# A change to a kernel

A Trainium2 kernel in raw Bass. Each change is traced through the code before it is run; then its result is given, and at the end why.

## The inputs

From the reference program:

~~~python
kernel_name = 'mk_xattn_ffn_d1_seqx_r8_e438d3'
~~~

The reference program's inputs, by name, type and shape:

~~~text
x: float32 [64, 64, 128]
ctx_1024: float32 [64, 64, 128]
mask_BxS2_ff1: float32 [64, 64]
L0_xattn_Wq: float32 [128, 128]
L0_xattn_bq: float32 [128]
L0_xattn_Wk: float32 [128, 128]
L0_xattn_bk: float32 [128]
L0_xattn_Wv: float32 [128, 128]
L0_xattn_bv: float32 [128]
L0_xattn_Wo: float32 [128, 128]
L0_xattn_bo: float32 [128]
L0_ffn_gate_w: float32 [128, 8]
L0_ffn_c_fc: float32 [8, 128, 512]
L0_ffn_fc_bias: float32 [8, 1, 512]
L0_ffn_c_proj: float32 [8, 512, 128]
L0_ffn_proj_bias: float32 [8, 1, 128]
~~~

## The kernel

This version passes the check below. Parts that the changes do not touch are left out, as marked.

~~~python
from contextlib import ExitStack
import concourse.bass as bass
import numpy as np
from concourse import mybir
F32 = mybir.dt.float32
F32R = mybir.dt.float32r
BF16 = mybir.dt.bfloat16
I32 = mybir.dt.int32
U32 = mybir.dt.uint32
ALU = mybir.AluOpType
ACT = mybir.ActivationFunctionType
AX = mybir.AxisListType
P = 128
TG = 4
NOWHERE = 1.0e6
EPS = 1e-5
def wait_before(engine, sem, value, met):
    if not isinstance(value, int):
        value = engine.compute_val(value)
    engine.wait_ge(met, 1)
    engine.wait_ge(sem, value)
def wait_later(engine, sem, value):
    if not isinstance(value, int) or value > 0:
        engine.wait_ge(sem, value)
class Chain:
    def __init__(self, engine, sem, per, turn):
        self.engine, self.sem, self.per, self.base, self.k = engine, sem, per, turn * per, 0
    def step(self, instruction):
        self.k += 1
        instruction.then_inc(self.sem, 1)
        self.engine.wait_ge(self.sem, self.base + self.k)
    def mark(self, instruction):
        self.k += 1
        instruction.then_inc(self.sem, 1)
    def end(self):
        assert self.k == self.per, (self.k, self.per)
def xattn_moe(nc, x, ctx_in, mask, wq, bq, wk, bk, wv, bv, wo, bo, gate_w, c_fc, fc_bias, c_proj, proj_bias, out):
    B, S, D = x.shape
    E, _, HID = c_fc.shape
    N = B * S
    H, DH = 16, D // 16
    PAIRS = H // 2
    GROUPS = N // (TG * P)
    TILES = N // P
    BG = TG * P // S
    TOK = TG * P
    CAP = int(1.25 * N * 2 / E)
    J = CAP // P
    HC = HID // P
    LINE = 2 * N
    ROW = D + 3
    SCALE = float(np.float32(1.0) / np.sqrt(np.float32(DH)))
    LOOPS = (GROUPS - 2) // 2
    assert S == 64 and D == P and CAP == J * P and GROUPS % 2 == 0 and E == 8
    x_v = x.rearrange("b s d -> (b s) d").rearrange("(t p) d -> p t d", p=P)
    ctx_v = ctx_in.rearrange("b s d -> (b s) d").rearrange("(t p) d -> p t d", p=P)
    out_v = out.rearrange("b s d -> (b s) d").rearrange("(t p) d -> p t d", p=P)
    lines = nc.dram_tensor("lines", [E * LINE, ROW], F32, kind="Internal").ap()
    lines_fill = lines.rearrange("(e l) r -> e l r", e=E)[:, N:N + CAP, :].rearrange("e (p j) r -> p e (j r)", p=P)
    out_rows = out.rearrange("b s d -> (b s) d")
    with ExitStack() as stack:
        def sb(name, shape, dt=F32):
            return stack.enter_context(nc.sbuf_tensor(name, shape, dt))
        def sem(name):
            return stack.enter_context(nc.semaphore(name))
        bank = [stack.enter_context(nc.psum_tensor(f"bank{i}", [P, 512], F32)) for i in range(8)]
        score_bank, pt_bank, r_bank, o_bank, misc_a, misc_b = bank[0:2], bank[2], bank[3], bank[4:6], bank[6], bank[7]
        ident = sb("ident", [P, P])
        mask_rows = sb("mask_rows", [P, B, S], BF16)
        three_ones = sb("three_ones", [P, P], BF16)
        before = sb("before", [P, P], BF16)
        all_ones = sb("all_ones", [P, P], BF16)
        iota8 = sb("iota8", [P, E])
        sign = sb("sign", [P, 2, E])
        number = sb("number", [P, TILES])
        slot = sb("slot", [P, J])
# ... lines 77 to 118 left out
        row = [sb(f"row{i}", [P, TG, ROW]) for i in range(2)]
        rows_at = [sb(f"rows_at{i}", [P, TG, 2], I32) for i in range(2)]
        stats2 = sb("stats2", [P, TG, 6])
        aggr2 = sb("aggr2", [P, TG, 2])
        rstd2 = sb("rstd2", [P, 4, TG])
        x2T = sb("x2T", [P, TOK])
        logits = sb("logits", [P, TG, E])
        best = sb("best", [P, TG, 8])
        best_at = sb("best_at", [P, TG, 8], U32)
        chosen = sb("chosen", [P, TG, 2, E], BF16)
        signed = sb("signed", [P, TG, 2, E], BF16)
        gap = sb("gap", [P, 3, TG])
        place = sb("place", [P, TG, 2, E])
        place_f = sb("place_f", [P, TG, 2])
        start_i = sb("start_i", [P, E], I32)
        n_first = sb("n_first", [P, E])
        n_all = sb("n_all", [P, E])
        first_f = sb("first_f", [P, E])
        xs = [sb(f"xs{i}", [P, J, ROW]) for i in range(2)]
        fc_s = [sb(f"fc_s{i}", [P, HID]) for i in range(2)]
        pj_s = [sb(f"pj_s{i}", [P, HC, D]) for i in range(2)]
        xsT = [[sb(f"xsT{i}_{part}", [P, CAP], F32R) for part in ("high", "low")] for i in range(2)]
        fc_r = [[sb(f"fc_r{i}_{part}", [P, HID], F32R) for part in ("high", "low")] for i in range(2)]
        hT = sb("hT", [P, HC, CAP])
        y_s = [k_blk[0][:, 0:3, :].rearrange("p a b -> p (a b)")[:, 0:CAP].rearrange("p (j d) -> p j d", d=D),
               k_blk[0][:, 4:7, :].rearrange("p a b -> p (a b)")[:, 0:CAP].rearrange("p (j d) -> p j d", d=D)]
        y_at = [sb(f"y_at{i}", [P, J], I32) for i in range(2)]
        slot_w = [sb(f"slot_w{i}", [P, J]) for i in range(2)]
        slot_t = sb("slot_t", [P, 4, J])
        fill = xs[0]
        names = """bo_loaded gate_loaded w_loaded wk_loaded small_loaded x_loaded0 x_loaded ctx_loaded0 ctx_loaded1 k_placed0 k_placed1 mask_placed stats_done ones_made
            consts_made fill_made filled setup v_bias_done out_bias_done heads_made inverted ln1_step rstd1_half rstd1_done rstd2_half centred
            xn_done xT_done cT_done k_done q_done v_done attn_done x2T_done logits_done ranks_done bias_done ffn_loaded keys_cleared0 keys_cleared1 values_cleared
            xT_copied cT_copied k_copied q_copied v_copied x2T_copied biased
            scores_done top_done shifted exp_done sum_step recip_done probsT_done probsT_copied
            heads_done recipT_copied o_scaled o_joined res_done ln2_step rstd2_done row_done
            route_step chosen_done gap_exp place_step scattered0 scattered1
            window_step start_done xs_loaded0 xs_loaded1 fc_loaded0 fc_loaded1 pj_loaded0 pj_loaded1
            xsT_done xsT_step xsT_split fc_step fc_split up_done gelu_done down_done slot_step y_done y_step y_scattered0 y_scattered1
            stored""".split()
        s = {n: sem(n) for n in names}
        x_loaded0, ln1_step = s["x_loaded0"], s["ln1_step"]
        ctx_loaded, k_placed = [s["ctx_loaded0"], s["ctx_loaded1"]], [s["k_placed0"], s["k_placed1"]]
        scattered, xs_loaded = [s["scattered0"], s["scattered1"]], [s["xs_loaded0"], s["xs_loaded1"]]
        fc_loaded, pj_loaded = [s["fc_loaded0"], s["fc_loaded1"]], [s["pj_loaded0"], s["pj_loaded1"]]
        piece_loaded = [sem(f"piece_loaded{i}") for i in range(2)]
        y_scattered = [s["y_scattered0"], s["y_scattered1"]]
        AHEAD = 2
        LN1_STEPS, LN2_STEPS, ROUTE_STEPS, PLACE_STEPS, WINDOW_STEPS, SLOT_STEPS = 7, 8, 11, 7, 6, 6
        MIDDLE = dict(logits=0, choose=1, exp_gap=2, cT=0, xT=1, k=1, q=2, join1=2, attn=3, v=4, ranks=2, place=3, residual=5,
                      join0=6, normalise2=6, x2T=7)
        LAST = dict(logits=0, choose=1, exp_gap=2, ranks=1, place=2, join1=1, attn=2, residual=4, normalise2=6, x2T=7,
                    join0=6)
        def groups(engine, body):
            body(0, 0, 0, True, False)
            body(1, 0, 1, False, False)
            with engine.Fori(1, GROUPS // 2 - 1) as i:
                body(2 * i, i, 0, False, False)
                body(2 * i + 1, i, 1, False, False)
            body(GROUPS - 2, GROUPS // 2 - 1, 0, False, False)
            body(GROUPS - 1, GROUPS // 2 - 1, 1, False, True)
        def experts(engine, body):
            body(0, 0, 0, False)
            body(1, 0, 1, False)
            with engine.Fori(1, E // 2 - 1) as i:
                body(2 * i, i, 0, False)
                body(2 * i + 1, i, 1, False)
            body(E - 2, E // 2 - 1, 0, False)
            body(E - 1, E // 2 - 1, 1, True)
        block = stack.enter_context(nc.Block())
        @block.sync
        def _(sp):
            def load_ctx(g, par):
                sp.dma_start(ctx_s[par][:, :, :], ctx_v[:, bass.ds(g * TG, TG), :]).then_inc(ctx_loaded[par], 16)
            def store_residual(g):
                wait_before(sp, s["res_done"], g + 1, s["consts_made"])
                sp.dma_start(out_v[:, bass.ds(g * TG, TG), :], res[:, bass.ds(g * TG, TG), :]).then_inc(s["stored"], 16)
            def place_keys(g, par):
                wait_before(sp, s["k_copied"], g + 1, s["consts_made"])
                for pair in range(PAIRS):
                    r = slice(2 * DH * pair, 2 * DH * (pair + 1))
                    sp.dma_start(k_blk[par][r, pair, :], kT[r, :]).then_inc(k_placed[par], 16)
# ... lines 201 to 215 left out
            def body(g, half, par, first, last):
                if not (last or first):
                    wait_before(sp, s["cT_done"], g, s["consts_made"])
                    load_ctx(g + 1, 1 - par)
                if not last:
                    if not first:
                        wait_before(sp, s["scores_done"], BG * g, s["consts_made"])
                    place_keys(g + 1, 1 - par)
                if not first:
                    store_residual(g - 1)
            groups(sp, body)
            store_residual(GROUPS - 1)
            def load_weights(e, par):
                sp.dma_start(fc_s[par][:, :], c_fc.rearrange("e d h -> d e h")[:, bass.ds(e, 1), :].rearrange("d e h -> d (e h)")
                             ).then_inc(fc_loaded[par], 16)
                sp.dma_start(pj_s[par][:, :, :], c_proj.rearrange("e (c p) d -> p e c d", p=P)[:, bass.ds(e, 1), :, :]
                             .rearrange("p e c d -> p (e c) d")).then_inc(pj_loaded[par], 16)
            def window_start(e):
                return sp.value_load(start_i[0:1, bass.ds(e, 1)], min_val=0, max_val=E * LINE - CAP)
            def load_window(par, start):
                sp.dma_start(xs[par][:, :, :].rearrange("p j r -> p (j r)"),
                             lines[bass.ds(start, CAP), :].rearrange("(p j) r -> p (j r)", p=P)).then_inc(xs_loaded[par], 16)
            load_weights(0, 0)
            load_weights(1, 1)
            sp.wait_ge(s["start_done"], 1)
            starts = [window_start(e) for e in range(2)]
            for par in range(2):
                sp.wait_ge(scattered[par], 16 * 2 * TG * GROUPS // 2)
            for i, (j0, j1) in enumerate(((0, 4), (4, 8), (8, J))):
                sp.dma_start(xs[0][:, j0:j1, :], lines[bass.ds(starts[0], CAP), :].rearrange("(p j) r -> p j r", p=P)[:, j0:j1, :]
                             ).then_inc(s["xs_loaded0"] if i == 2 else piece_loaded[i], 16)
            load_window(1, starts[1])
            with sp.Fori(0, E // 2 - 1) as i:
                for par in range(2):
                    e = 2 * i + par
                    wait_before(sp, s["down_done"], J * (e + 1), s["consts_made"])
                    load_weights(e + 2, par)
                    wait_before(sp, s["slot_step"], SLOT_STEPS * (e + 1), s["consts_made"])
                    wait_before(sp, s["xsT_done"], 3 * (e + 1), s["consts_made"])
                    load_window(par, window_start(e + 2))
            sp.wait_ge(s["stored"], 16 * GROUPS)
        @block.gpsimd
        def _(pool):
            pool.memset(ident[:, :], 0.0).then_inc(s["consts_made"], 1)
            pool.memset(before[:, :], 1.0).then_inc(s["consts_made"], 1)
            pool.wait_ge(s["consts_made"], 2)
            pool.affine_select(out=ident[:, :], in_=ident[:, :], compare_op=ALU.not_equal, fill=1.0, base=0,
                               pattern=[[-1, P]], channel_multiplier=1).then_inc(s["consts_made"], 1)
            pool.affine_select(out=before[:, :], in_=before[:, :], compare_op=ALU.is_gt, fill=0.0, base=0,
                               pattern=[[1, P]], channel_multiplier=-1).then_inc(s["consts_made"], 1)
            pool.memset(eps_t[:, :], EPS)
            pool.memset(minus_t[:, :], -1.0)
            pool.memset(half_t[:, :], -0.5).then_inc(s["consts_made"], 1)
            pool.wait_ge(s["consts_made"], 5)
            def rstd(variance, half, out_, n, gate, done):
                pool.tensor_tensor(half, variance, eps_t[:, 0:n], ALU.add).then_inc(s["rstd1_half"], 1)
                pool.wait_ge(s["rstd1_half"], gate)
                pool.tensor_tensor(out_, half, half_t[:, 0:n], ALU.pow).then_inc(done, 1)
            def normalise1(g, par, loop=True):
                wait_later(pool, s["xT_done"], g - 1)
                x_g = res[:, bass.ds(g * TG, TG), :]
                m, q = (a[:, bass.ds(g * TG, TG)].rearrange("p (t b) -> p t b", b=1).to_broadcast([P, TG, D]) for a in (mean1, rstd1))
                pool.tensor_tensor(xn[par][:, :, :], x_g, m, ALU.subtract).then_inc(s["centred"], 1)
                pool.wait_ge(s["centred"], g)
                pool.tensor_tensor(xn[par][:, :, :], xn[par][:, :, :], q, ALU.mult).then_inc(s["xn_done"], 1)
            def bias_residual(g, read=False):
                if not read:
                    wait_before(pool, s["centred"], g, s["consts_made"])
                r = res[:, bass.ds(g * TG, TG), :]
                pool.tensor_tensor(r, r, out_bias[:, :].rearrange("p (a d) -> p a d", a=1).to_broadcast([P, TG, D]), ALU.add).then_inc(s["biased"], 1)
            pool.memset(k_blk[0][:, :, :], 0.0).then_inc(s["keys_cleared0"], 1)
            pool.wait_ge(ln1_step, LN1_STEPS)
            rstd(ln[:, 1, 0:TG], ln[:, 2, 0:TG], ln[:, 3, 0:TG], TG, 1, s["rstd1_done"])
            for i in range(2):
                pool.memset(v_blk[i][:, :, :, :, :], 0.0).then_inc(s["values_cleared"], 1)
            pool.iota(iota8[:, :], pattern=[[1, E]], base=0, channel_multiplier=0, allow_small_or_imprecise_dtypes=True)
            pool.iota(next_row[:, :, :], pattern=[[1, 2], [LINE, E]], base=N - 1, channel_multiplier=0, allow_small_or_imprecise_dtypes=True)
            pool.iota(middle[:, :], pattern=[[LINE, E]], base=N, channel_multiplier=0, allow_small_or_imprecise_dtypes=True)
            pool.iota(number[:, :], pattern=[[P, TILES]], base=0, channel_multiplier=1, allow_small_or_imprecise_dtypes=True)
            pool.iota(slot[:, :], pattern=[[1, J]], base=0, channel_multiplier=J, allow_small_or_imprecise_dtypes=True)
            pool.memset(all_ones[:, :], 1.0)
            pool.memset(sign[:, 0, :], -1.0)
            pool.memset(sign[:, 1, :], 1.0).then_inc(s["consts_made"], 1)
            pool.wait_ge(s["setup"], 4)
            for i in range(3):
                pool.dma_start(mask_rows[i:i + 1, :, :], mask_p[:, i, :]).then_inc(s["mask_placed"], 16)
            pool.memset(k_blk[1][:, :, :], 0.0).then_inc(s["keys_cleared1"], 1)
            pool.memset(fill[:, :, :], 0.0).then_inc(s["fill_made"], 1)
            pool.wait_ge(s["fill_made"], 1)
            pool.memset(fill[:, :, D + 2:D + 3], NOWHERE).then_inc(s["fill_made"], 1)
            pool.wait_ge(ln1_step, 2 * LN1_STEPS)
            rstd(ln[:, 1, TG:TILES], ln[:, 2, TG:TILES], ln[:, 3, TG:TILES], TILES - TG, 2, s["rstd1_done"])
            pool.wait_ge(s["rstd1_done"], 2)
            normalise1(1, 1)
            def route(g, half, par, tiles=range(TG)):
                wait_before(pool, s["place_step"], PLACE_STEPS * (g + 1), s["consts_made"])
                for t in tiles:
                    for k in range(2):
                        pool.indirect_dma_start(
                            lines, bass.IndirectOffsetOnAxis(ap=rows_at[par][:, t, k:k + 1], axis=0), row[par][:, t, :], None,
                            bounds_check=E * LINE - 1, oob_is_err=False).then_inc(scattered[par], 16)
            def power2(g):
                pool.wait_ge(s["ln2_step"], LN2_STEPS * (g + 1))
                wait_later(pool, s["row_done"], g)
                pool.tensor_tensor(rstd2[:, 2, :], aggr2[:, :, 0], minus_t[:, :], ALU.mult)
                rstd(aggr2[:, :, 1], rstd2[:, 0, :], rstd2[:, 1, :], TG, g + 3, s["rstd2_half"])
                pool.wait_ge(s["rstd2_half"], g + 1)
                pool.tensor_tensor(rstd2[:, 3, :], rstd2[:, 1, :], rstd2[:, 2, :], ALU.mult).then_inc(s["rstd2_done"], 1)
            def spread(n, k):
                wait_later(pool, s["heads_done"], n - 1)
                pool.wait_ge(s["inverted"], n + 1)
                pool.tensor_tensor(recip_rows[k % 2][:, :, :, :].rearrange("p a h c -> p a (h c)"),
                                   recip[:, k % 4, :].rearrange("p (a b) -> p a b", b=1).to_broadcast([P, PAIRS, 2 * DH]),
                                   half_rows[:, :, :].rearrange("p (b h) c -> p b (h c)", b=1).to_broadcast([P, PAIRS, 2 * DH]),
                                   ALU.mult).then_inc(s["recip_done"], 1)
            def body(g, half, par, first, last):
                at = LAST if last else MIDDLE
# ... lines 333 to 372 left out
        def _(act):
            for i, b_ in enumerate((bq, bk, bv)):
                act.dma_start(cols[:, i:i + 1], b_.rearrange("(p a) -> p a", a=1)).then_inc(s["small_loaded"], 16)
            act.dma_start(mask_in[:, :], mask).then_inc(s["small_loaded"], 16)
            def copy(dst, src, done, **bias):
                act.activation(dst, src, ACT.Identity, **bias).then_inc(done, 1)
            def copy_cT(g):
                act.wait_ge(s["cT_done"], g + 1)
                wait_later(act, s["v_done"], g)
                copy(cT[:, :], misc_a[:, :], s["cT_copied"])
            def copy_xT(g):
                act.wait_ge(s["xT_done"], g + 1)
                wait_later(act, s["q_done"], g)
                copy(xT[:, :], misc_b[:, :], s["xT_copied"])
            def copy_k(g, half, par):
                act.wait_ge(s["k_done"], g + 1)
                wait_later(act, k_placed[1 - par], 16 * PAIRS * (half if par == 0 else half + 1))
                copy(kT[:, :], misc_a[:, :], s["k_copied"], bias=cols[:, 1:2])
            def copy_q(g, par):
                act.wait_ge(s["q_done"], g + 1)
                for h2 in range(2):
                    copy(q_blk[par][:, :, h2, :], misc_a[:, :].rearrange("p (b q) -> p b q", b=BG), s["q_copied"],
                         bias=q_bias[:, h2:h2 + 1], scale=q_scale[:, h2:h2 + 1])
            def copy_v(g, par):
                act.wait_ge(s["v_done"], g + 1)
                for pp in range(2):
                    r = slice(S * pp, S * (pp + 1))
                    copy(v_blk[par][r, :, :, pp, :].rearrange("k b j c -> k (b j) c"),
                         misc_a[r, :].rearrange("k (a c) -> k a c", c=2 * DH), s["v_copied"])
            def exp(n, k):
                act.wait_ge(s["shifted"], n + 1)
                act.activation(probs[k % 4][:, :, :], probs[k % 4][:, :, :], ACT.Exp).then_inc(s["exp_done"], 1)
            def copy_probsT(n, b, first):
                act.wait_ge(s["probsT_done"], n + 1)
                if not (first and b < 2):
                    act.wait_ge(s["heads_done"], n - 1)
                copy(pT[b % 2][:, :], pt_bank[:, :], s["probsT_copied"])
            def copy_recipT(quad, first):
                act.wait_ge(s["heads_done"], 4 * (quad + 1))
                if not first:
                    act.wait_ge(s["o_scaled"], quad)
                copy(rT[:, :], r_bank[:, :], s["recipT_copied"])
            def copy_x2T(g):
                act.wait_ge(s["x2T_done"], g + 1)
                wait_later(act, s["logits_done"], g)
                copy(x2T[:, :], misc_a[:, :], s["x2T_copied"])
            def normalise2(g, half, par):
                act.wait_ge(s["rstd2_done"], g + 1)
                wait_later(act, scattered[par], 16 * 2 * TG * half)
                for t in range(TG):
                    last = act.activation(row[par][:, t, 0:D], res[:, bass.ds(g * TG + t, 1), :].rearrange("p a d -> p (a d)"),
                                          ACT.Identity, bias=rstd2[:, 3, t:t + 1], scale=rstd2[:, 1, t:t + 1])
                last.then_inc(s["row_done"], 1)
            def exp_gap(g):
                act.wait_ge(s["chosen_done"], g + 1)
                act.activation(gap[:, 1, :], gap[:, 0, :], ACT.Exp).then_inc(s["gap_exp"], 1)
# ... lines 429 to 463 left out
                            copy_v(g + 1, 1 - par)
                    if not first:
                        if b == at["normalise2"]:
                            normalise2(g - 1, half if par == 1 else half - 1, 1 - par)
                        if b == at["x2T"]:
                            copy_x2T(g - 1)
            groups(act, body)
            copy_recipT(2 * GROUPS - 1, False)
            exp_gap(GROUPS - 2)
            normalise2(GROUPS - 1, GROUPS // 2 - 1, 1)
            copy_x2T(GROUPS - 1)
            exp_gap(GROUPS - 1)
            act.activation(gelu_of[:, :], half_t[:, 0:1], ACT.Gelu)
            def gelus(e, half, par, last):
                act.wait_ge(s["bias_done"], e + 1)
                for c in range(HC):
                    for i, (a, b) in enumerate(((0, 512), (512, 1024), (1024, CAP))):
                        act.wait_ge(s["up_done"], 3 * HC * e + 3 * c + i + 1)
                        act.activation(hT[:, c, a:b], bank[(3 * c + i) % 4][:, 0:b - a], ACT.Gelu,
                                       bias=fc_e[par][:, c:c + 1]).then_inc(s["gelu_done"], 1)
            experts(act, gelus)
        @block.vector
        def _(dve):
            v = nc.vector
            v.memset(mask_rows[:, :, :], 0.0).then_inc(s["setup"], 1)
            def ln1(t0, t1, turn):
                ch = Chain(dve, ln1_step, LN1_STEPS, turn)
                m, var, tmp = ln[:, 0, t0:t1], ln[:, 1, t0:t1], ln[:, 2, t0:t1]
                st = stats[:, t0:t1, :]
                ch.step(v.tensor_tensor(m, st[:, :, 1], st[:, :, 4], ALU.add))
                ch.step(v.tensor_scalar(m, m, 0.5, None, ALU.mult))
                ch.step(v.tensor_tensor(tmp, st[:, :, 1], m, ALU.subtract))
                ch.step(v.tensor_tensor(tmp, tmp, tmp, ALU.mult))
                ch.step(v.tensor_tensor(var, st[:, :, 2], st[:, :, 5], ALU.add))
                ch.step(v.tensor_scalar(var, var, 1.0 / D, None, ALU.mult))
                ch.step(v.tensor_tensor(var, var, tmp, ALU.add))
                ch.end()
            dve.wait_ge(x_loaded0, 16)
            for t in range(TG):
# ... lines 503 to 506 left out
            for t in range(TG):
                last = v.tensor_scalar(xn[0][:, t, :], res[:, t, :], mean1[:, t:t + 1], rstd1[:, t:t + 1], ALU.subtract, ALU.mult)
            last.then_inc(s["xn_done"], 1)
            dve.wait_ge(s["consts_made"], 5)
            v.reduce_sum(q_scale[:, :], ident[:, :].rearrange("p (a h d) -> p h a d", h=2, d=DH), AX.XY).then_inc(s["out_bias_done"], 1)
            dve.wait_ge(s["out_bias_done"], 1)
            v.tensor_scalar(q_scale[:, :], q_scale[:, :], SCALE, None, ALU.mult).then_inc(s["setup"], 1)
            dve.wait_ge(s["setup"], 2)
            dve.wait_ge(s["small_loaded"], 16 * 4)
            v.tensor_scalar(q_bias[:, :], q_scale[:, :], cols[:, 0:1], None, ALU.mult).then_inc(s["setup"], 1)
            mch = Chain(dve, s["window_step"], 6, 0)
            mch.step(v.tensor_scalar(mask_f[:, 0, :], mask_in[:, :], -1.0, 1.0, ALU.mult, ALU.add))
# ... lines 519 to 537 left out
            def top_of(n, k):
                dve.wait_ge(s["scores_done"], n + 1)
                sc = score_bank[k % 2][:, :].rearrange("p (a k) -> p a k", k=S)
                v.reduce_max(top[:, k % 4, :], sc, AX.X).then_inc(s["top_done"], 1)
            def shift(n, k):
                sc = score_bank[k % 2][:, :].rearrange("p (a k) -> p a k", k=S)
                wait_later(dve, s["probsT_done"], n - 3)
                dve.wait_ge(s["top_done"], n + 1)
                v.tensor_tensor(probs[k % 4][:, :, :], sc,
                                top[:, k % 4, :].rearrange("p (a b) -> p a b", b=1).to_broadcast([P, PAIRS, S]),
                                ALU.subtract).then_inc(s["shifted"], 1)
            def sums(n, k):
                dve.wait_ge(s["exp_done"], n + 1)
                v.reduce_sum(total[:, k % 4, :], probs[k % 4][:, :, :], AX.X).then_inc(s["sum_step"], 1)
            def invert(n, k):
                dve.wait_ge(s["sum_step"], n + 1)
                v.reciprocal(recip[:, k % 4, :], total[:, k % 4, :]).then_inc(s["inverted"], 1)
            def scale_heads(quad, q2):
                dve.wait_ge(s["recipT_copied"], quad + 1)
                v.tensor_tensor(o_mul[q2][:, :, :, :].rearrange("p b h q -> p (b h q)"), o_bank[q2][:, :], rT[:, :], ALU.mult).then_inc(s["o_scaled"], 1)
            def join_heads(quad, par, q2):
                dve.wait_ge(s["o_scaled"], quad + 1)
                v.tensor_tensor(oT[par][:, q2 * 256:(q2 + 1) * 256].rearrange("p (b q) -> p b q", b=4),
                                o_mul[q2][:, :, 0, :], o_mul[q2][:, :, 1, :], ALU.add).then_inc(s["o_joined"], 1)
            def residual(g):
                dve.wait_ge(s["attn_done"], g + 2)
                dve.wait_ge(s["biased"], g + 1)
                r = res[:, bass.ds(g * TG, TG), :]
                v.tensor_tensor(r, misc_b[:, :].rearrange("p (t d) -> p t d", t=TG), r, ALU.add).then_inc(s["res_done"], 1)
            def statistics(g):
                wait_before(dve, s["res_done"], g + 1, s["setup"])
                for t in range(TG):
                    v.bn_stats(stats2[:, t, :], res[:, bass.ds(g * TG + t, 1), :].rearrange("p a d -> p (a d)")).then_inc(s["ln2_step"], 1)
            def mean_variance(g):
                wait_before(dve, s["ln2_step"], LN2_STEPS * g + TG, s["setup"])
                for t in range(TG):
                    v.bn_aggr(aggr2[:, t, :], stats2[:, t, :]).then_inc(s["ln2_step"], 1)
            def read_logits(g):
                dve.wait_ge(s["logits_done"], g + 1)
                v.tensor_copy(logits[:, :, :].rearrange("p t e -> p (t e)"), misc_b[:, 0:TG * E]).then_inc(s["route_step"], 1)
            def best_logits(g):
                wait_before(dve, s["route_step"], ROUTE_STEPS * g + 1, s["setup"])
                for t in range(TG):
                    v.max(best[:, t, :], logits[:, t, :]).then_inc(s["route_step"], 1)
            def best_experts(g):
                wait_before(dve, s["route_step"], ROUTE_STEPS * g + 1 + TG, s["setup"])
                for t in range(TG):
                    v.max_index(best_at[:, t, :], best[:, t, :], logits[:, t, :]).then_inc(s["route_step"], 1)
            def choose(g):
                dve.wait_ge(s["route_step"], ROUTE_STEPS * g + 1 + 2 * TG)
                wait_later(dve, s["ranks_done"], g)
                v.tensor_tensor(chosen[:, :, :, :],
                                best_at[:, :, 0:2].rearrange("p t (k a) -> p t k a", a=1).to_broadcast([P, TG, 2, E]),
                                iota8[:, :].rearrange("p (a b e) -> p a b e", a=1, b=1).to_broadcast([P, TG, 2, E]),
                                ALU.is_equal).then_inc(s["route_step"], 1)
                v.tensor_tensor(gap[:, 0, :], best[:, :, 1], best[:, :, 0], ALU.subtract).then_inc(s["chosen_done"], 1)
            def sign_choice(g):
                dve.wait_ge(s["route_step"], ROUTE_STEPS * g + 2 + 2 * TG)
                v.tensor_tensor(signed[:, :, :, :].rearrange("p t k e -> p t (k e)"), chosen[:, :, :, :].rearrange("p t k e -> p t (k e)"),
                                sign[:, :, :].rearrange("p k e -> p (k e)").rearrange("p (a c) -> p a c", a=1).to_broadcast([P, TG, 2 * E]),
                                ALU.mult).then_inc(s["route_step"], 1)
            nr = next_row[:, :, :].rearrange("p k e -> p (k e)")
            def rows_by_expert(g, ranks=misc_b):
                dve.wait_ge(s["ranks_done"], g + 1)
                v.tensor_tensor(place[:, :, :, :].rearrange("p t k e -> p t (k e)"),
                                ranks[:, 0:TG * 2 * E].rearrange("p (t c) -> p t c", t=TG),
                                nr.rearrange("p (a c) -> p a c", a=1).to_broadcast([P, TG, 2 * E]), ALU.add).then_inc(s["place_step"], 1)
                dve.wait_ge(s["place_step"], PLACE_STEPS * g + 1)
                v.tensor_tensor(nr, ranks[:, TG * 2 * E:(TG + 1) * 2 * E], nr, ALU.add).then_inc(s["place_step"], 1)
            def rows_of_choice(g):
                v.tensor_tensor(place[:, :, :, :], place[:, :, :, :], chosen[:, :, :, :], ALU.mult).then_inc(s["place_step"], 1)
            def sum_rows(g):
                dve.wait_ge(s["place_step"], PLACE_STEPS * g + 3)
                v.reduce_sum(place_f[:, :, :], place[:, :, :, :], AX.X).then_inc(s["place_step"], 1)
                dve.wait_ge(s["gap_exp"], g + 1)
                v.tensor_scalar(gap[:, 2, :], gap[:, 1, :], 1.0, None, ALU.add).then_inc(s["place_step"], 1)
            def first_weight(g, par):
                dve.wait_ge(s["place_step"], PLACE_STEPS * g + 5)
                v.tensor_copy(rows_at[par][:, :, :], place_f[:, :, :])
                v.reciprocal(row[par][:, :, D], gap[:, 2, :]).then_inc(s["place_step"], 1)
            def second_weight(g, par):
                dve.wait_ge(s["place_step"], PLACE_STEPS * g + 6)
                v.tensor_copy(row[par][:, :, D + 2], number[:, bass.ds(g * TG, TG)])
                v.tensor_tensor(row[par][:, :, D + 1], row[par][:, :, D], gap[:, 1, :], ALU.mult).then_inc(s["place_step"], 1)
            def residual_at_once(g):
                residual(g)
                statistics(g)
                mean_variance(g)
            def choose_at_once(g):
                read_logits(g)
                best_logits(g)
                best_experts(g)
                choose(g)
                sign_choice(g)
            def place_at_once(g, par, ranks=misc_b):
                rows_by_expert(g, ranks)
                rows_of_choice(g)
                sum_rows(g)
                first_weight(g, par)
                second_weight(g, par)
# ... lines 638 to 707 left out
            choose(GROUPS - 2)
            sign_choice(GROUPS - 2)
            residual_at_once(GROUPS - 1)
            place_at_once(GROUPS - 2, 0, score_bank[0])
            choose_at_once(GROUPS - 1)
            place_at_once(GROUPS - 1, 1)
            wch = Chain(dve, s["window_step"], WINDOW_STEPS, 1)
            wch.step(v.tensor_scalar(first_f[:, :], middle[:, :], -float(CAP), None, ALU.add))
            wch.step(v.tensor_scalar(n_all[:, :], next_row[:, 0, :], 1.0, None, ALU.add))
            wch.step(v.tensor_tensor(first_f[:, :], first_f[:, :], n_all[:, :], ALU.max))
            v.tensor_copy(start_i[:, :], first_f[:, :]).then_inc(s["start_done"], 1)
            wch.step(v.tensor_tensor(n_first[:, :], middle[:, :], first_f[:, :], ALU.subtract))
            wch.step(v.tensor_tensor(n_all[:, :], next_row[:, 1, :], middle[:, :], ALU.subtract))
            wch.step(v.tensor_tensor(n_all[:, :], n_all[:, :], n_first[:, :], ALU.add))
            wch.end()
            def split_weights(e, half, par):
                high, low = (part[:, :] for part in fc_r[par])
                dve.wait_ge(fc_loaded[par], 16 * (half + 1))
                v.tensor_copy(high, fc_s[par][:, :]).then_inc(s["fc_step"], 1)
                v.tensor_copy(fc_e[par][:, :], fc_b[:, bass.ds(e * HC, HC)]).then_inc(s["bias_done"], 1)
                dve.wait_ge(s["fc_step"], e + 1)
                v.tensor_tensor(low, fc_s[par][:, :], high, ALU.subtract).then_inc(s["fc_split"], 1)
            def split_tokens(e, par, i):
                a, b = 512 * i, min(512 * (i + 1), CAP)
                high, low = (part[:, a:b] for part in xsT[par])
                dve.wait_ge(s["xsT_done"], 3 * e + i + 1)
                wait_later(dve, s["up_done"], 3 * HC * (e - 1))
                v.tensor_copy(high, bank[4 + i % 2][:, 0:b - a]).then_inc(s["xsT_step"], 1)
                dve.wait_ge(s["xsT_step"], 3 * e + i + 1)
                v.tensor_tensor(low, bank[4 + i % 2][:, 0:b - a], high, ALU.subtract).then_inc(s["xsT_split"], 1)
            def weigh(e, par, i):
                j0, j1 = 4 * i, min(4 * i + 4, J)
                n = j1 - j0
                dve.wait_ge(s["down_done"], J * e + j1)
                v.tensor_tensor(y_s[par][:, j0:j1, :], bank[6 + i % 2][:, 0:n * D].rearrange("p (j d) -> p j d", j=n),
                                pj_b[:, bass.ds(e, 1), :].to_broadcast([P, n, D]), ALU.add).then_inc(s["y_step"], 1)
                dve.wait_ge(s["y_step"], 3 * e + i + 1)
                v.tensor_tensor(y_s[par][:, j0:j1, :], y_s[par][:, j0:j1, :],
                                slot_w[par][:, j0:j1].rearrange("p (j a) -> p j a", a=1).to_broadcast([P, n, D]), ALU.mult).then_inc(s["y_done"], 1)
            def weigh_slots(e, half, par):
                wait_later(dve, y_scattered[par], 16 * J * half)
                if isinstance(e, int) and e == 0:
                    for piece in piece_loaded:
                        dve.wait_ge(piece, 16)
                dve.wait_ge(xs_loaded[par], 16 * (half + 1))
                w0, w1, num = (xs[par][:, :, D + i] for i in range(3))
                sel, diff, none = (slot_t[:, i, :] for i in range(3))
# ... lines 755 to 760 left out
                ch.mark(v.tensor_tensor(y_at[par][:, :], num, none, ALU.add))
                dve.wait_ge(s["slot_step"], ch.base + SLOT_STEPS)
                ch.end()
            def expert(e, half, par, last):
                weigh_slots(e, half, par)
                if not last:
                    nh = half if par == 0 else half + 1
                    split_weights(e + 1, nh, 1 - par)
                    split_tokens(e + 1, 1 - par, 0)
                    split_tokens(e + 1, 1 - par, 1)
                weigh(e, par, 0)
                if not last:
                    split_tokens(e + 1, 1 - par, 2)
                weigh(e, par, 1)
                weigh(e, par, 2)
# ... lines 776 to 781 left out
        def _(pe):
            mm = nc.tensor.matmul
            def transposed(dst, src, done):
                for t in range(TG):
                    last = nc.tensor.transpose(dst[:, t * P:(t + 1) * P], src[:, t, 0:D], ident[:, :])
                last.then_inc(done, 1)
            def task_cT(g, par, ctx_count):
                pe.wait_ge(ctx_loaded[par], 16 * ctx_count)
                transposed(misc_a, ctx_s[par], s["cT_done"])
            def task_xT(g, par):
                pe.wait_ge(s["xn_done"], g + 1)
                transposed(misc_b, xn[par], s["xT_done"])
            def task_k(g):
                pe.wait_ge(s["cT_copied"], g + 1)
                mm(misc_a[:, :], wk_s, cT[:, :], start=True, stop=True).then_inc(s["k_done"], 1)
            def task_q(g):
                pe.wait_ge(s["xT_copied"], g + 1)
                pe.wait_ge(s["k_copied"], g + 1)
                mm(misc_a[:, :], wq_s, xT[:, :], start=True, stop=True).then_inc(s["q_done"], 1)
            def task_v(g):
                pe.wait_ge(s["q_copied"], 2 * (g + 1))
                w = wv_s.rearrange("p (j a c) -> p j a c", a=2, c=2 * DH)
                for b in range(BG):
                    for pp in range(2):
                        last = mm(misc_a[S * pp:S * (pp + 1), b * S:(b + 1) * S].rearrange("k (j c) -> k j c", j=TG),
                                  cT[:, b * S:(b + 1) * S], w[:, :, pp, :], start=True, stop=True)
                last.then_inc(s["v_done"], 1)
            def task_attn(g, par):
                pe.wait_ge(s["o_joined"], 2 * (g + 1))
                for t in range(TG):
                    last = mm(misc_b[:, t * D:(t + 1) * D], oT[par][:, t * P:(t + 1) * P], wo_s, start=True, stop=True)
                last.then_inc(s["attn_done"], 1)
            def task_x2T(g, par):
                pe.wait_ge(s["row_done"], g + 1)
                transposed(misc_a, row[par], s["x2T_done"])
            def task_logits(g):
                pe.wait_ge(s["x2T_copied"], g + 1)
                pe.wait_ge(s["res_done"], g + 1)
                for t in range(TG):
                    for h in range(2):
                        last = mm(misc_b[S * h:S * (h + 1), t * E:(t + 1) * E], x2T[:, t * P + S * h:t * P + S * (h + 1)], gate_s[:, :],
                                  start=True, stop=True)
                last.then_inc(s["logits_done"], 1)
            def task_ranks(g, into=misc_b):
                pe.wait_ge(s["route_step"], ROUTE_STEPS * (g + 1))
                c = 2 * E
# ... lines 828 to 835 left out
            def scores(n, b, par):
                wait_later(pe, s["shifted"], n - 1)
                m = mask_rows[:, bass.ds(n, 1), :].to_broadcast([P, PAIRS, S])
                bank_ = score_bank[b % 2][:, :].rearrange("p (a k) -> p a k", k=S)
                mm(bank_, three_ones[:, :], m, start=True, stop=False)
                mm(bank_, q_blk[par][:, b, :, :].rearrange("p h q -> p (h q)"), k_blk[par][:, :, b * S:(b + 1) * S],
                   start=False, stop=True).then_inc(s["scores_done"], 1)
            def group_placed(half, par):
                pe.wait_ge(s["q_copied"], 2 * (2 * half + par + 1))
                pe.wait_ge(k_placed[par], 16 * PAIRS * (half + 1))
# ... lines 846 to 878 left out
            pe.wait_ge(s["small_loaded"], 16 * 4)
            mm(misc_b[:, 0:D], cols[:, 2:3].to_broadcast([P, P]), wo_s, start=True, stop=True).then_inc(s["attn_done"], 1)
            scores(AHEAD, AHEAD, 0)
            pe.wait_ge(s["gate_loaded"], 16)
# ... lines 883 to 930 left out
            groups(pe, body)
            heads(BG * GROUPS - 1, BG - 1, 1, None)
            g = GROUPS - 1
            task_logits(g - 1)
            pe.wait_ge(s["route_step"], ROUTE_STEPS * (g - 1) + 1)
            task_attn(g, 1)
            task_ranks(g - 1, score_bank[0])
            task_x2T(g, 1)
            task_logits(g)
            task_ranks(g)
            def slots_T(e, half, par, i):
                if isinstance(e, int) and e == 0 and i < 2:
                    pe.wait_ge(piece_loaded[i], 16)
                else:
                    pe.wait_ge(xs_loaded[par], 16 * (half + 1))
                wait_later(pe, s["xsT_split"], 3 * e + (1 if i == 2 else 0))
                for j in range(4 * i, min(4 * i + 4, J)):
                    last = nc.tensor.transpose(bank[4 + i % 2][:, (j - 4 * i) * P:(j - 4 * i + 1) * P], xs[par][:, j, 0:D], ident[:, :])
                last.then_inc(s["xsT_done"], 1)
            def up(e, par):
                pe.wait_ge(s["fc_split"], e + 1)
                for c in range(HC):
                    for i, (a, b) in enumerate(((0, 512), (512, 1024), (1024, CAP))):
                        u = 3 * c + i
                        if c == 0:
                            pe.wait_ge(s["xsT_split"], 3 * e + i + 1)
                        if u >= 4:
                            pe.wait_ge(s["gelu_done"], 3 * HC * e + u - 3)
                        for k, (w, t) in enumerate(((0, 0), (0, 1), (1, 0))):
                            last = mm(bank[u % 4][:, 0:b - a], fc_r[par][w][:, c * P:(c + 1) * P], xsT[par][t][:, a:b], start=k == 0, stop=k == 2)
                        last.then_inc(s["up_done"], 1)
            def down(e, par, tiles):
                for j in tiles:
                    if j % 4 == 0:
                        pe.wait_ge(s["gelu_done"], 3 * HC * (e + 1) - 2 + j // 4)
                    if j == 0:
                        wait_later(pe, s["y_step"], 3 * e)
                    if j == 8:
                        pe.wait_ge(s["y_step"], 3 * e + 1)
                    for c in range(HC):
                        last = mm(bank[6 + (j // 4) % 2][:, (j % 4) * D:(j % 4 + 1) * D], hT[:, c, j * P:(j + 1) * P], pj_s[par][:, c, :],
                                  start=c == 0, stop=c == HC - 1)
                    last.then_inc(s["down_done"], 1)
            def expert(e, half, par, last):
                nh = half if par == 0 else half + 1
                up(e, par)
                if not last:
                    slots_T(e + 1, nh, 1 - par, 0)
                    slots_T(e + 1, nh, 1 - par, 1)
                pe.wait_ge(pj_loaded[par], 16 * (half + 1))
                down(e, par, range(0, 4))
                if not last:
                    slots_T(e + 1, nh, 1 - par, 2)
                down(e, par, range(4, J))
            for i in range(3):
                slots_T(0, 0, 0, i)
            experts(pe, expert)
_INS = ["x", "ctx_1024", "mask_BxS2_ff1", "L0_xattn_Wq", "L0_xattn_bq", "L0_xattn_Wk", "L0_xattn_bk", "L0_xattn_Wv",
        "L0_xattn_bv", "L0_xattn_Wo", "L0_xattn_bo", "L0_ffn_gate_w", "L0_ffn_c_fc", "L0_ffn_fc_bias",
        "L0_ffn_c_proj", "L0_ffn_proj_bias"]
def kernel(**inputs):
    import concourse.bacc as bacc
    from concourse.bass_utils import run_bass_kernel_spmd
    nc = bacc.Bacc("TRN2", target_bir_lowering=False, num_devices=1)
    arrays, args = {}, []
    for name in _INS:
        a = np.ascontiguousarray(inputs[name])
        if name == "L0_ffn_fc_bias":
            e, _, h = a.shape
            a = np.ascontiguousarray(a.reshape(e * (h // P), P).T)
        arrays[f"in_{name}"] = a
        args.append(nc.dram_tensor(f"in_{name}", a.shape, mybir.dt.from_np(a.dtype), kind="ExternalInput").ap())
    shape = inputs["x"].shape
    args.append(nc.dram_tensor("out_x", shape, F32, kind="ExternalOutput").ap())
# ... lines 1005 to 1008 left out
~~~

## The check

Each version is built for the chip and then run in the instruction-level simulator with its race detector on. The run must end, and the outputs must be finite and agree with the reference within bounds. A version can fail by a data race, a semaphore race, a deadlock, NaN or inf, wrong values, a read of memory that it has not written, or a refusal by the build. The simulator fills memory that was never written with NaN and refuses most reads of bytes that still belong to an earlier tile. The race detector takes semaphore waits and drains, with what follows from them, as order. Queue order serves between TensorE's matmuls and transposes, except in the row-tile case below; on another engine it does not order a compute instruction's write after an earlier compute instruction's read, whatever the distance. It also counts as data races, when nothing orders them, two engines on one PSUM bank and 32-partition quadrant, reads included; two matmuls from different row tiles of one tiling mode into one bank and quadrant; and two Pool instructions in which different Q7 cores both read or both write the same 16 partitions, the cores being counted from each operand's start partition. A wait on an engine's compute instruction covers its earlier compute instructions. Most reads of SBUF or PSUM bytes last written under another tensor's name are refused, padding included.

## Change 1, to the kernel above

~~~diff
--- before.py
+++ after.py
@@ -46,6 +46,7 @@
     TOK = TG * P
     CAP = int(1.25 * N * 2 / E)
     J = CAP // P
+    SURE = 8
     HC = HID // P
     LINE = 2 * N
     ROW = D + 3
@@ -131,6 +132,10 @@
         place = sb("place", [P, TG, 2, E])
         place_f = sb("place_f", [P, TG, 2])
         start_i = sb("start_i", [P, E], I32)
+        long_bit = sb("long_bit", [P, E])
+        is_long = sb("is_long", [P, E])
+        long_f = sb("long_f", [P, 1])
+        long_i = sb("long_i", [P, 1], I32)
         n_first = sb("n_first", [P, E])
         n_all = sb("n_all", [P, E])
         first_f = sb("first_f", [P, E])
@@ -153,7 +158,7 @@
             scores_done top_done shifted exp_done sum_step recip_done probsT_done probsT_copied
             heads_done recipT_copied o_scaled o_joined res_done ln2_step rstd2_done row_done
             route_step chosen_done gap_exp place_step scattered0 scattered1
-            window_step start_done xs_loaded0 xs_loaded1 fc_loaded0 fc_loaded1 pj_loaded0 pj_loaded1
+            window_step long_step long_done start_done xs_loaded0 xs_loaded1 fc_loaded0 fc_loaded1 pj_loaded0 pj_loaded1
             xsT_done xsT_step xsT_split fc_step fc_split up_done gelu_done down_done slot_step y_done y_step y_scattered0 y_scattered1
             stored""".split()
         s = {n: sem(n) for n in names}
@@ -233,8 +238,8 @@
             def window_start(e):
                 return sp.value_load(start_i[0:1, bass.ds(e, 1)], min_val=0, max_val=E * LINE - CAP)
             def load_window(par, start):
-                sp.dma_start(xs[par][:, :, :].rearrange("p j r -> p (j r)"),
-                             lines[bass.ds(start, CAP), :].rearrange("(p j) r -> p (j r)", p=P)).then_inc(xs_loaded[par], 16)
+                sp.dma_start(xs[par][:, :, :], lines[bass.ds(start, CAP), :].rearrange("(j p) r -> p j r", p=P)
+                             ).then_inc(xs_loaded[par], 16)
             load_weights(0, 0)
             load_weights(1, 1)
             sp.wait_ge(s["start_done"], 1)
@@ -242,7 +247,7 @@
             for par in range(2):
                 sp.wait_ge(scattered[par], 16 * 2 * TG * GROUPS // 2)
             for i, (j0, j1) in enumerate(((0, 4), (4, 8), (8, J))):
-                sp.dma_start(xs[0][:, j0:j1, :], lines[bass.ds(starts[0], CAP), :].rearrange("(p j) r -> p j r", p=P)[:, j0:j1, :]
+                sp.dma_start(xs[0][:, j0:j1, :], lines[bass.ds(starts[0], CAP), :].rearrange("(j p) r -> p j r", p=P)[:, j0:j1, :]
                              ).then_inc(s["xs_loaded0"] if i == 2 else piece_loaded[i], 16)
             load_window(1, starts[1])
             with sp.Fori(0, E // 2 - 1) as i:
@@ -292,7 +297,9 @@
             pool.iota(next_row[:, :, :], pattern=[[1, 2], [LINE, E]], base=N - 1, channel_multiplier=0, allow_small_or_imprecise_dtypes=True)
             pool.iota(middle[:, :], pattern=[[LINE, E]], base=N, channel_multiplier=0, allow_small_or_imprecise_dtypes=True)
             pool.iota(number[:, :], pattern=[[P, TILES]], base=0, channel_multiplier=1, allow_small_or_imprecise_dtypes=True)
-            pool.iota(slot[:, :], pattern=[[1, J]], base=0, channel_multiplier=J, allow_small_or_imprecise_dtypes=True)
+            pool.iota(slot[:, :], pattern=[[P, J]], base=0, channel_multiplier=1, allow_small_or_imprecise_dtypes=True)
+            for e in range(E):
+                pool.memset(long_bit[:, e:e + 1], float(2 ** e))
             pool.memset(all_ones[:, :], 1.0)
             pool.memset(sign[:, 0, :], -1.0)
             pool.memset(sign[:, 1, :], 1.0).then_inc(s["consts_made"], 1)
@@ -476,10 +483,11 @@
             act.activation(gelu_of[:, :], half_t[:, 0:1], ACT.Gelu)
             def gelus(e, half, par, last):
                 act.wait_ge(s["bias_done"], e + 1)
-                for c in range(HC):
-                    for i, (a, b) in enumerate(((0, 512), (512, 1024), (1024, CAP))):
-                        act.wait_ge(s["up_done"], 3 * HC * e + 3 * c + i + 1)
-                        act.activation(hT[:, c, a:b], bank[(3 * c + i) % 4][:, 0:b - a], ACT.Gelu,
+                for i in range(3):
+                    a, b = 512 * i, min(512 * (i + 1), CAP)
+                    for c in range(HC):
+                        act.wait_ge(s["up_done"], 3 * HC * e + HC * i + c + 1)
+                        act.activation(hT[:, c, a:b], bank[c][:, 0:b - a], ACT.Gelu,
                                        bias=fc_e[par][:, c:c + 1]).then_inc(s["gelu_done"], 1)
             experts(act, gelus)
         @block.vector
@@ -720,6 +728,12 @@
             wch.step(v.tensor_tensor(n_all[:, :], next_row[:, 1, :], middle[:, :], ALU.subtract))
             wch.step(v.tensor_tensor(n_all[:, :], n_all[:, :], n_first[:, :], ALU.add))
             wch.end()
+            lch = Chain(dve, s["long_step"], 3, 0)
+            lch.step(v.tensor_scalar(is_long[:, :], n_all[:, :], float(SURE * P), None, ALU.is_gt))
+            lch.step(v.tensor_tensor(is_long[:, :], is_long[:, :], long_bit[:, :], ALU.mult))
+            lch.step(v.reduce_sum(long_f[:, :], is_long[:, :], AX.X))
+            lch.end()
+            v.tensor_copy(long_i[:, :], long_f[:, :]).then_inc(s["long_done"], 1)
             def split_weights(e, half, par):
                 high, low = (part[:, :] for part in fc_r[par])
                 dve.wait_ge(fc_loaded[par], 16 * (half + 1))
@@ -947,43 +961,61 @@
                 for j in range(4 * i, min(4 * i + 4, J)):
                     last = nc.tensor.transpose(bank[4 + i % 2][:, (j - 4 * i) * P:(j - 4 * i + 1) * P], xs[par][:, j, 0:D], ident[:, :])
                 last.then_inc(s["xsT_done"], 1)
-            def up(e, par):
-                pe.wait_ge(s["fc_split"], e + 1)
+            def up(e, par, i):
+                a, b = 512 * i, min(512 * (i + 1), CAP)
+                if i == 0:
+                    pe.wait_ge(s["fc_split"], e + 1)
+                pe.wait_ge(s["xsT_split"], 3 * e + i + 1)
                 for c in range(HC):
-                    for i, (a, b) in enumerate(((0, 512), (512, 1024), (1024, CAP))):
-                        u = 3 * c + i
-                        if c == 0:
-                            pe.wait_ge(s["xsT_split"], 3 * e + i + 1)
-                        if u >= 4:
-                            pe.wait_ge(s["gelu_done"], 3 * HC * e + u - 3)
-                        for k, (w, t) in enumerate(((0, 0), (0, 1), (1, 0))):
-                            last = mm(bank[u % 4][:, 0:b - a], fc_r[par][w][:, c * P:(c + 1) * P], xsT[par][t][:, a:b], start=k == 0, stop=k == 2)
-                        last.then_inc(s["up_done"], 1)
-            def down(e, par, tiles):
-                for j in tiles:
-                    if j % 4 == 0:
-                        pe.wait_ge(s["gelu_done"], 3 * HC * (e + 1) - 2 + j // 4)
-                    if j == 0:
-                        wait_later(pe, s["y_step"], 3 * e)
-                    if j == 8:
-                        pe.wait_ge(s["y_step"], 3 * e + 1)
+                    if i > 0:
+                        pe.wait_ge(s["gelu_done"], 3 * HC * e + HC * (i - 1) + c + 1)
+                    for k, (w, t) in enumerate(((0, 0), (0, 1), (1, 0))):
+                        last = mm(bank[c][:, 0:b - a], fc_r[par][w][:, c * P:(c + 1) * P], xsT[par][t][:, a:b], start=k == 0, stop=k == 2)
+                    last.then_inc(s["up_done"], 1)
+            def down(e, par, i):
+                pe.wait_ge(s["gelu_done"], 3 * HC * e + HC * (i + 1))
+                if i == 0:
+                    wait_later(pe, s["y_step"], 3 * e)
+                if i == 2:
+                    pe.wait_ge(s["y_step"], 3 * e + 1)
+                for j in range(4 * i, min(4 * i + 4, J)):
                     for c in range(HC):
-                        last = mm(bank[6 + (j // 4) % 2][:, (j % 4) * D:(j % 4 + 1) * D], hT[:, c, j * P:(j + 1) * P], pj_s[par][:, c, :],
+                        last = mm(bank[6 + i % 2][:, (j % 4) * D:(j % 4 + 1) * D], hT[:, c, j * P:(j + 1) * P], pj_s[par][:, c, :],
                                   start=c == 0, stop=c == HC - 1)
                     last.then_inc(s["down_done"], 1)
+            def nothing(into, done, count):
+                for k in range(count):
+                    mm(into[:, 0:8], all_ones[:, :], all_ones[:, 0:8], start=True, stop=True).then_inc(done, 1)
+            def up_rest(e, par):
+                with pe.If((long_experts >> e) & 1):
+                    up(e, par, 2)
+                with pe.Else():
+                    pe.wait_ge(s["gelu_done"], 3 * HC * e + 2 * HC)
+                    nothing(bank[HC - 1], s["up_done"], HC)
+            def down_rest(e, par):
+                with pe.If((long_experts >> e) & 1):
+                    down(e, par, 2)
+                with pe.Else():
+                    pe.wait_ge(s["y_step"], 3 * e + 1)
+                    nothing(bank[6], s["down_done"], J - SURE)
             def expert(e, half, par, last):
                 nh = half if par == 0 else half + 1
-                up(e, par)
+                up(e, par, 0)
+                up(e, par, 1)
                 if not last:
                     slots_T(e + 1, nh, 1 - par, 0)
                     slots_T(e + 1, nh, 1 - par, 1)
+                up_rest(e, par)
                 pe.wait_ge(pj_loaded[par], 16 * (half + 1))
-                down(e, par, range(0, 4))
+                down(e, par, 0)
                 if not last:
                     slots_T(e + 1, nh, 1 - par, 2)
-                down(e, par, range(4, J))
+                down(e, par, 1)
+                down_rest(e, par)
             for i in range(3):
                 slots_T(0, 0, 0, i)
+            pe.wait_ge(s["long_done"], 1)
+            long_experts = pe.value_load(long_i[0:1, 0:1], min_val=0, max_val=2 ** E - 1)
             experts(pe, expert)
 _INS = ["x", "ctx_1024", "mask_BxS2_ff1", "L0_xattn_Wq", "L0_xattn_bq", "L0_xattn_Wk", "L0_xattn_bk", "L0_xattn_Wv",
         "L0_xattn_bv", "L0_xattn_Wo", "L0_xattn_bo", "L0_ffn_gate_w", "L0_ffn_c_fc", "L0_ffn_fc_bias",
~~~

### Trace

1. Hunks in order.
   - `SURE = 8` is a constant.
   - `long_bit`, `is_long`, `long_f`, `long_i` are new SBUF tensors, 32 + 32 + 4 + 4 bytes per partition.
   - `long_step` and `long_done` are new semaphores.
   - `load_window` and the three pieces change to `(j p) r -> p j r`. They touch `xs`, `xs_loaded` and `piece_loaded`.
   - `slot` iota becomes `[[P, J]]` with multiplier 1, and Pool memsets the columns of `long_bit`.
   - `gelus` loops over i outside and c inside, reading `bank[c]`.
   - DVE gets a chain that ends in `long_i` and `long_done`.
   - PE: `up` and `down` are cut by i. `up_rest` and `down_rest` use `pe.If`/`pe.Else`, with `nothing` as a stand-in. PE loads `long_experts`.

2. Constants. CAP = 0.3125 N and N = 512·GROUPS, so CAP = 160·GROUPS. This must be a multiple of 128, and the pieces `(8, J)` with three chunks of four need 8 < J ≤ 12. GROUPS = 8 gives N = 4096, CAP = 1280, J = 10, so chunk 2 is 256 columns. The old ring was `bank[u % 4]`, with transposes in banks 4 and 5 and `down` in 6 and 7. `bank[c]` keeps within banks 0 to 3 for HC = 4, which the trace uses.

3. Layout. Do the window rows and slot numbers agree? Row j·128+p lands in `xs[p, j]`, and `slot` holds 128·j + p. They match. The j slices of the first window cover 0:4, 4:8 and 8:10. When the valid count is at most 1024, the used slots have j ≤ 7. `weigh_slots` is partly left out, so its comparison is not visible, but `slot` is consistent with the new order.

4. New operands. `long_bit` is written by Pool before the `sign` memset that increments `consts_made`. DVE already uses `next_row` and `iota8`, written in that same stretch, far earlier than the new chain. `is_long` reads `n_all` after the last `wch.step` wait. Each of the three steps in `lch` waits on `long_step`, giving 1, 2, 3 and `per` = 3. `long_f` is waited for before the copy, and PE waits `long_done` ≥ 1 before `value_load`. The largest mask is 255, within `max_val`. `all_ones` is bf16 [128,128] and both operands of the stand-in matmul come from it, so the stand-in is a legal matmul of 8 columns.

5. Semaphore totals. Does the Else branch keep counts? `up_done`: 4 + 4 + 4 = 12 = 3·HC either way. `down_done`: 4 + 4 + 2 = 10 = J either way, as `J - SURE` = 2. ACT runs all 12 gelus whichever branch PE takes, waiting `3*HC*e + HC*i + c + 1`: 9, 10, 11, 12 for e = 0, i = 2. The counts agree, and the cycle PE → ACT → PE advances: `up(e, 1)` at c waits gelu number c+1, which needs only up number c+1.

6. Deadlock across DVE? PE at e = 0 issues up 0, up 1, then `slots_T(1,…,0)` and `(1,…,1)`, waiting `xsT_split` ≥ 3, which the initial split of expert 0 gives. DVE `split_tokens(1,…,0)` waits `xsT_done` ≥ 4 and no gelu. `down(0, 0)` gives `down_done` 4, so `weigh(0,0,0)` runs. `slots_T(1,…,2)` waits `xsT_split` ≥ 4, reached from bank 4's first piece. Then `weigh(…,1)` needs 8 and `weigh(…,2)` needs 10. All are supplied.

7. Else branch of `up_rest`, at e = 0. It waits `gelu_done` ≥ 8, so all reads of chunk 1 from banks 0 to 3 are over. Four 8-column matmuls go into bank 3, bringing `up_done` to 9, 10, 11, 12. Does ACT meet PE in bank 3 here? Gelu c = 3 waits 12, after the last of them. Gelus c = 0, 1, 2 read banks 0 to 2, which the stand-ins do not touch. Values there are chunk 1's finite products, and `hT[:, c, 1024:1280]` gets finite data that nothing reads in this branch. That place closes.

8. Else branch of `down_rest`. It waits `y_step` ≥ 1, so the first DVE read of bank 6 is over, then writes 8 columns twice. `weigh(0,0,2)` waits `down_done` ≥ 10 and reads 256 columns of bank 6, written in chunk 0. This is finite and belongs to slots without a token.

9. What guards banks 0 to 3 for the next expert? `up(1, …, 0)` writes `bank[c]`, and its gelu wait stands under `if i > 0:`, so chunk 0 has none. Its only waits are `fc_split` ≥ 2 and `xsT_split` ≥ 4. In the old code the last `down` tile waited `3*HC*(e+1) - 2 + 2` = 12, every gelu of the expert, and so covered the next `up`. In the If branch `down(0, par, 2)` still waits `3*HC*e + HC*3` = 12. In the Else branch that wait is absent.

10. Follow PE through Else at e = 0 for another path to gelus 9 to 12. `up_rest` waits gelu 8; then come `pj_loaded`; `down(0)` waits gelu 4; `slots_T(1,…,2)` waits `xs_loaded` and `xsT_split`; `down(1)` waits gelu 8; `down_rest` waits `y_step` 1; then `up(1, …, 0)`. The greatest gelu value waited is 8.
    Could DVE carry the order? `weigh` waits `down_done`, `split_tokens` waits `xsT_done` and `up_done`, and `split_weights` waits `fc_loaded`, which SP issues after `down_done` or at the start. None waits on `gelu_done`, and `xsT_split` and `fc_split` come from those functions. `y_step` 1 comes from `weigh(…,0)`, which needs `down_done` 4. So nothing orders ACT's read of `bank[0][:, 0:256]` by gelu 9 before PE's matmul into `bank[0]` for expert 1.

11. Is the branch certain to run? There are two choices for each of 4096 tokens, 8192 rows over 8 experts, a mean of exactly 1024. `is_gt` 1024 cannot hold for all eight, and only expert 7 has no successor, so for drawn data some expert among 0 to 6 being at or below 1024 is practically sure.

12. Does timing excuse it? ACT's four short gelus probably finish while PE runs `down`, so values likely come out right. But between two engines the check takes only waits and drains, with what follows from them, as order. The Trainium skill's PSUM page states that a TensorE write and a ScalarE read of one bank and quadrant are not arbitrated by the hardware and must be guarded by semaphore, per bank and quadrant.

13. A second place of the same kind: `fc_e[par]` is rewritten by `split_weights(e + 2, …)` after `fc_loaded`, which follows `down_done` of e. With Else that no longer implies the four last gelus of e, which read `fc_e[par]` as bias. This is reached later than step 10.

14. Weighing. Counts, layout and new tensors close. The build's handling of `long_experts >> e` with a loop value is not settled by the lines, but nothing speaks against it. The fault met first is the unguarded reuse of banks 0 to 3 after an expert that takes Else. The forecast is a data race between ACT's last gelus and PE's next `up`.

Verdict before the run: it fails with a data race (chance of passing: 8 in 100).

### Result

The version failed with a data race.

~~~text
PsumBankConflict: PSUM bank conflict (core 0): PE WRITE(bank0) and the earlier Activation READ(bank0) both use PSUM bank 0, partitions 0-31, and nothing orders them: the earlier instruction is Activation instruction #264 and engine PE is only synchronized with Activation instructions through #263.
Prior Instruction I-1794 : ACT Activation wait:S[up_done]>=9 out=[dt.float32@hT_set+1024:[[5120, 128], [1, 256]]] in=[dt.float32@bank0_set:[[512, 128], [1, 256]], dt.float32@fc_e0_set:[[4, 128], [1, 1]], 1, 0] func=ActivationFunctionType.Gelu  update:S[gelu_done]++1
Current Instruction I-5020 :  PE Matmult wait:S[xsT_split]>=4 out=[dt.float32@bank0_set:[[512, 128], [1, 512]]] in=[dt.float32r@xsT1_high_set:[[1280, 128], [1, 512]], dt.float32r@fc_r1_high_set:[[512, 128], [1, 128]]] start_tensor_calc=True stop_tensor_calc=False tile_size=(128, 128) tile_position=(0, 0) 
~~~

## Trying a fix

Steps 9 and 10 found it: Activation #264, waiting `up_done` ≥ 9, is gelu 9; #263 is gelu 8, and PE's I-5020 opens `up(1, …, 0)`. Restoring the wait for gelu 12 in `down_rest`'s Else, before `down_done` rises, also closes step 13's `fc_e` reuse.

~~~diff
--- before.py
+++ after.py
@@ -998,4 +998,5 @@
                 with pe.Else():
                     pe.wait_ge(s["y_step"], 3 * e + 1)
+                    pe.wait_ge(s["gelu_done"], 3 * HC * (e + 1))
                     nothing(bank[6], s["down_done"], J - SURE)
             def expert(e, half, par, last):
~~~

Both branches now reach gelu 12 before the last `down_done` increments, so the next `up` and the reload that leads to rewriting `fc_e` are ordered after every gelu. No deadlock arises: the stand-ins have already brought `up_done` to 12. No semaphore total changes. What remains is a fault hidden later, such as the branch inside the loop or output columns whose slots are all empty, whose lines are partly left out. Chance of passing: 83 in 100.

The patched version passed the check.

The run confirms that order holds and that values pass with `pe.If` kept; the patched version was not run on a chip. The patch cures the fault: no later matmul or bias rewrite can overtake the reads. It gives up, in Else, overlap of the last gelus with the final stand-ins and the next expert's first matmuls. No message reported the `fc_e` reuse; that it was a fault rests on the code.

## Why change 1 failed

The rule is on the Trainium skill's PSUM page and in the check: two engines on one bank and quadrant must be ordered, and the check takes semaphore waits and drains as order. Before the change, `down` waited for the expert's last gelu before tile 8, whatever the routing, and the next `up` stood behind that wait in PE's queue. The chip does not arbitrate; if the accesses coincide, it raises a collision and reads go wrong. Whether they would coincide was not run.

The trace in hindsight. The forecast of a data race was right. Steps 9 and 10 decided it, and their finding holds.

Step 9 is off in one detail on which nothing turns: with `if j % 4 == 0:` and J = 10 the old wait for 12 stood before tile j = 8, the first of the last chunk, not at the last tile.

Step 11's inference that some expert takes Else is borne out, as expert 0 did. The result settles step 2's J = 10 and HC = 4, and that the build accepts the `pe.If` with the shifted register, left open in step 14. Steps 3 and 4 lean partly on left-out lines of `weigh_slots` and DVE; the passing run bears their conclusions out.

To carry over. When work on one engine is put under a runtime branch with stand-ins that keep the counts, list every wait in the skipped branch and check which later reuse of a bank or buffer relied on it, since equal increments do not replace a lost wait.
